# A change to a kernel

A Trainium2 kernel in raw Bass. Each change is traced through the code before it is run; then its result is given, and at the end why.

## The inputs

From the reference program:

~~~python
kernel_name = 'mk_gnn_preln_d4_gnn_r32_772ee2'
~~~

The reference program's inputs, by name, type and shape:

~~~text
x: float32 [3125, 96]
src: int32 [53125]
dst: int32 [53125]
edge_attr_4: float32 [53125, 4]
L0_gnn_W_in: float32 [96, 96]
L0_gnn_b_in: float32 [96]
L0_gnn_gcn_W: float32 [3, 96, 96]
L0_gnn_gcn_b: float32 [3, 96]
L0_gnn_W_out: float32 [96, 96]
L0_gnn_b_out: float32 [96]
L1_gnn_W_node: float32 [96, 96]
L1_gnn_b_node: float32 [96]
L1_gnn_g_node: float32 [96]
L1_gnn_beta_node: float32 [96]
L1_gnn_W_edge: float32 [4, 96]
L1_gnn_b_edge: float32 [96]
L1_gnn_g_edge: float32 [96]
L1_gnn_beta_edge: float32 [96]
L1_gnn_W_msg: float32 [288, 96]
L1_gnn_b_msg: float32 [96]
L1_gnn_g_msg: float32 [96]
L1_gnn_beta_msg: float32 [96]
L2_gnn_W: float32 [96, 96]
L2_gnn_att_src: float32 [96]
L2_gnn_att_dst: float32 [96]
L2_gnn_bias: float32 [96]
L3_gnn_Wl: float32 [96, 96]
L3_gnn_bl: float32 [96]
L3_gnn_Wr: float32 [96, 96]
L3_gnn_gamma: float32 [96]
L3_gnn_beta: float32 [96]
~~~

## The kernel

This version passes the check below. Parts that the changes do not touch are left out, as marked.

~~~python
import concourse.bass as bass
import numpy as np
from concourse import mybir
from contextlib import ExitStack
DT = mybir.dt
ALU = mybir.AluOpType
ACT = mybir.ActivationFunctionType
AX = mybir.AxisListType
N, E, D, DE = 3125, 53125, 96, 4
P = 125
B = N // P
T = E // P
W = 20
NWIN = -(-N // W)
NPAD = N + 1
U = 12
S = -(-(T + NWIN - 1) // U) * U
# ... lines 18 to 21 left out
RC, RR = 5, T // 5
ROUND = 12582912.0
G = 5
NG = B // G
STAT_GROUPS = [(i * 2000, 4, 500) for i in range(26)] + [(52000, 3, 375)]
STAT_AT = {l * 7 * B + 8 + 16 * i: 9 * l + i for l in range(3) for i in range(9)}
PB = [(b * 500, min(500, N - b * 500)) for b in range(7)]
DST = PB[-1:] + PB[:-1]
NCH = T // G
BY_PE = 5
GROUPS = (NCH - BY_PE) // 4
SHARES = ((0, 7), (7, 13), (13, 19), (19, B))
HOT_SLOTS = 14
# ... lines 35 to 40 stand in the diff
STEPS = [(k, i) for k in range(len(DST)) for i in range(B)]
LEAD = 8
SLOTS = 6
ESLOTS = 3
# ... lines 45 to 47 left out
def build_program(nc, x, dst_tiles, src_tiles, dst_lanes, dst_runs, src_runs, src_last_steps, edge_attr_T, weights_T,
# ... lines 49 to 51 left out
    with ctx:
        def sb(name, shape, dt):
            return ctx.enter_context(nc.sbuf_tensor(name, shape, dt))
        def sem(name):
            return ctx.enter_context(nc.semaphore(name))
# ... lines 57 to 61 left out
                assert at[0] <= region.shape[1], at[0]
                return piece
            return take
        P_dram = nc.dram_tensor("src_part", [N, D], fp32).ap()
# ... lines 66 to 71 stand in the diff
        CT = sb("counts_T", [P, B, NPAD], fp16)
        CT_words = CT[:, :, :].rearrange("p b n -> p (b n)").bitcast(fp32)
        NWORDS = B * NPAD // 2
        CT_own = [CT[:, :, :].rearrange("p b n -> p (b n)")[:, 0:(B - 1) * (NPAD + P)].rearrange("p (b w) -> p b w", b=B - 1)[:, :, 0:P],
                  CT[:, B - 1:B, (B - 1) * P:B * P]]
        SETUP = 12600
        X = sb("X", [P, B, D], fp32)
        AR = sb("arena", [128, 9125], fp32)
# ... lines 80 to 83 left out
        ROWS = sb("node_row_params", [P, 4, D], fp32)
# ... lines 85 to 90 left out
        bn_rows = sb("bn_rows", [P, 2, D], fp32)
# ... lines 92 to 97 left out
        rows = take(1, 8 * T).rearrange("p (r t) -> p r t", r=8)
        rows_i = take(1, 2 * T).bitcast(i32).rearrange("p (r t) -> p r t", r=2)
# ... lines 100 to 117 left out
        run_ring = take(P, 2 * T).bitcast(i32).rearrange("p (r t) -> p r t", r=2)
# ... lines 119 to 127 left out
        X_words = X[:, :, :].rearrange("p b c -> p (b c)")
# ... lines 129 to 131 left out
        iota_n = X[:, :, :].rearrange("p b c -> p (b c)").bitcast(i16)[:, 0:3126]
# ... lines 133 to 136 left out
        same = take(P, T)
        QB = take(P, 2 * G * D).rearrange("p (s k c) -> p s k c", s=2, k=G)
        take(P, 4 * G)
        Z = take(P, 4 * G * D).rearrange("p (s k c) -> p s k c", s=4, k=G)
        dst_last = take(P, 1).bitcast(i32)
# ... lines 142 to 148 stand in the diff
        TAILS = AR[0:P, 6450:8850].rearrange("p (b c) -> p b c", c=D)
        CT_lent = CT[:, LENT:B, 0:N]
        take = carver(CT_words[:, LENT * NPAD // 2:])
        ea = take(DE + 1, 4 * G * P).rearrange("p (s w) -> p s w", s=4)
        RE = take(D, 2 * G * P).rearrange("p (s w) -> p s w", s=2)
        PH = take(P, B * D).bitcast(fp16).rearrange("p (s b c) -> p s b c", s=2, c=D)
        src_idx = take(P, T).bitcast(i32)
        NF = CT_words[:, NWORDS - B * D:].rearrange("p (b c) -> p b c", c=D)
# ... lines 157 to 175 left out
        dst_first = sb("dst_first", [P, 1], i32)
        H = AR[0:P, 0:2400].rearrange("p (b c) -> p b c", c=D)
# ... lines 178 to 181 left out
        maxima = take(P, len(PB))
# ... lines 183 to 187 left out
        Y = AR[0:P, 2400:4800].rearrange("p (b c) -> p b c", c=D)
# ... lines 189 to 192 left out
        TMP = [AR[0:P, 6000 + n0:6000 + n0 + nn // P * D].rearrange("p (b c) -> p b c", c=D) for n0, nn in PB]
        PS = ctx.enter_context(nc.psum_tensor("PS", [128, 4096], fp32))
        PT = [PS[:, 1024 * k:1024 * k + 640].rearrange("p (k c) -> p k c", c=128) for k in range(2)]
        PO = [PS[:, 2048 + 1024 * k:2048 + 1024 * k + 640].rearrange("p (k c) -> p k c", c=128) for k in range(2)]
        psR = [PS[0:P, 1024 * k:1024 * k + 640].rearrange("p (k c) -> p k c", c=128)[:, :, 0:D] for k in (1, 2)]
        psE = PT[0][0:D, :, 0:P]
        msg_sq = PS[0:P, 3584:3584 + G * D]
        psF = [PS[0:D, 512 * k:512 * k + 512] for k in (4, 5, 6, 7)]
        psF_all = PS[0:D, 2048:4096].rearrange("p (t n) -> p t n", t=4)
        POA = [PS[:, 512 * k:512 * k + 512].rearrange("p (k c) -> p k c", c=128) for k in (2, 3)]
        gathered = PS[0:D, 3072:3572]
        psLow = [PS[:, 512 * k:512 * k + 512] for k in (4, 5)]
        slots = [PS[0:P, 512 * k:512 * k + B * W] for k in range(BANKS)]
        PSO = [PS[0:D + 1, 512 * k:512 * k + 512] for k in range(2)]
        EXPS = [PS[0:P, 512 * k:512 * k + 512] for k in range(2, 5)]
        side = PS[0:P, 2560:3072]
        lin_row, abs_row = PS[0:P, 3072:3584], PS[0:P, 3584:4096]
# ... lines 210 to 214 left out
            sem("att_cols"), sem("max_step"), sem("acc_T"), sem("terms_ready"), sem("row_psum"), sem("row_sbuf"))
        abs_done, att_added, exp_done, w_done, att_psum = (
            sem("abs_done"), sem("att_added"), sem("exp_done"), sem("w_done"), sem("att_psum"))
        out_sbuf, out_T, out_read = sem("out_sbuf"), sem("out_T"), sem("out_read")
# ... lines 219 to 224 stand in the diff
        src_hots, src_hots_used, by_pe_ready, y_free = (
            sem("src_hots"), sem("src_hots_used"), sem("by_pe_ready"), sem("y_free"))
        attr_ones, sq_read = sem("attr_ones"), sem("sq_read")
        ld_attr = [sem(f"ld_attr{k}") for k in range(2)]
        ea_ones, stat_pre, feat_here, stat_sums = sem("ea_ones"), sem("stat_pre"), sem("feat_here"), sem("stat_sums")
# ... lines 230 to 235 left out
        pq_ready, p_stored, q_stored, q_first, d_scattered = (
            sem("pq_ready"), sem("p_stored"), sem("q_stored"), sem("q_first"), sem("d_scattered"))
        pre_psum, pre_relu, src_in, z_ready, q_step, s_step, y_done, sq_done, sq_summed, rpart_psum = (
            sem("pre_psum"), sem("pre_relu"), sem("src_in"), sem("z_ready"), sem("q_step"), sem("s_step"), sem("y_done"),
            sem("sq_done"), sem("sq_summed"), sem("rpart_psum"))
        last_idx, last_here, tails_hot, lanes_iota = sem("last_idx"), sem("last_here"), sem("tails_hot"), sem("lanes_iota")
        ld_dst, ld_last, node_part_done, layer_done = sem("ld_dst"), sem("ld_last"), sem("node_part_done"), sem("layer_done")
# ... lines 243 to 266 left out
        def before(it, c, end=NCH):
            return not isinstance(it, int) or 4 * it + c < end
        ld_edges, ld_rows, ld_w, ld_x, ld_p = sem("ld_edges"), sem("ld_rows"), sem("ld_w"), sem("ld_x"), sem("ld_p")
# ... lines 270 to 279 left out
        prod_psum, prod_used = sem("prod_psum"), sem("prod_used")
        top_ready = sem("top_ready")
        split_ready, agg_psum, agg_sbuf = sem("split_ready"), sem("agg_psum"), sem("agg_sbuf")
        var_ready, std_ready = sem("var_ready"), sem("std_ready")
# ... lines 284 to 288 left out
        def _(sp):
# ... lines 290 to 293 left out
            with nc.allow_non_contiguous_dma(reason="the last dst of each run"):
                sp.dma_start(run_last, dst_runs[:, T - 1:T]).then_inc(ld_edges, 16)
# ... lines 296 to 299 left out
            for k, row in enumerate((11, 12, 13, 4)):
                sp.dma_start(ROWS[:, k, :], bias_rows[row:row + 1, :].to_broadcast([P, D])).then_inc(ld_p, 16)
# ... lines 302 to 306 left out
            sp.dma_start(X[:, :, :], x.rearrange("(b p) c -> p b c", p=P)).then_inc(ld_x, 16)
# ... lines 308 to 310 left out
            sp.dma_start(CT_dram, CT_lent).then_inc(ct_stored, 16)
# ... lines 312 to 327 left out
            for k in range(4):
                sp.dma_start(ROWS[:, k, :], bias_rows[14 + k:15 + k, :].to_broadcast([P, D])).then_inc(ld_p, 16)
            sp.dma_start(dst_sb, dst_runs).then_inc(ld_dst, 16)
            sp.wait_ge(pq_ready, 1)
            sp.dma_start(Q_dram.rearrange("(b p) c -> p b c", p=P), H).then_inc(q_stored, 16)
            sp.wait_ge(pq_ready, 2)
            sp.dma_start(P_dram.rearrange("(b p) c -> p b c", p=P), Y).then_inc(p_stored, 16)
            sp.wait_ge(ea_ones, 1)
            sp.dma_start(src_idx, src_runs).then_inc(ld_idx, 16)
            def load_attr(it, c):
                (slot, used), i = ring(it, c, 4), it * 4 + c
                reach(sp, pre_psum, i - 3)
                sp.dma_start(ea[0:DE, slot, :], edge_attr_T[:, bass.ds(i * (G * P), G * P)]).then_inc(ld_ea[slot], 16)
            def load_dst(it, c):
                slot, i = c % 2, it * 4 + c
                if isinstance(i, int) and i == 0:
                    sp.wait_ge(y_free, 1)
                    sp.wait_ge(d_scattered, 16 * B)
                    with nc.allow_non_contiguous_dma(reason="the last dst of each run"):
                        sp.dma_start(dst_last, dst_runs[:, T - 1:T]).then_inc(ld_last, 16)
# ... lines 348 to 356 left out
            def traffic(it, c):
# ... lines 358 to 363 left out
                if c == BY_PE - 1:
                    load_src(1)
                if c >= 2:
# ... lines 367 to 374 stand in the diff
            store((NCH - 9) // 4, 8)
# ... lines 376 to 381 stand in the diff
                sp.dma_start(ROWS[:, k, :], bias_rows[row:row + 1, :].to_broadcast([P, D])).then_inc(ld_p, 16)
            sp.wait_ge(layer_done, 3)
            for k in range(2):
                sp.dma_start(ROWS[:, k, :], bias_rows[21 + k:22 + k, :].to_broadcast([P, D])).then_inc(ld_p, 16)
            for g in range(NG):
                sp.wait_ge(out_ready, g + 1)
                sp.dma_start(out.rearrange("(b p) c -> p b c", p=P)[:, G * g:G * g + G, :], X[:, G * g:G * g + G, :]
                             ).then_inc(stored, 16)
            sp.wait_ge(stored, 16 * NG)
        @block.gpsimd
        def _(pool):
# ... lines 393 to 406 left out
            pool.tensor_scalar(below[:, 0, 0:N], iota_n[:, 0:N], run_last, None, ALU.is_ge).then_inc(runs_below, 1)
            pool.tensor_scalar(below[:, 1, 0:N], iota_n[:, 0:N], run_last, None, ALU.is_gt).then_inc(runs_below, 1)
# ... lines 409 to 413 left out
            for q in range(2):
                for b in range(B):
                    n = q * B + b
                    if n >= 2:
                        pool.wait_ge(runs_counted, n - 1)
# ... lines 419 to 428 stand in the diff
            pool.wait_ge(q_stored, 16)
            pool.wait_ge(q_step, 1)
# ... lines 431 to 437 stand in the diff
                reach(pool, s_step, (i - 3) * G)
                reach(pool, sq_done, i - 3)
                for k in range(G if i < BY_PE else G - 1):
# ... lines 441 to 448 left out
            pool.wait_ge(last_idx, 1)
            for b in range(B):
                pool.indirect_dma_start(out=H[:, b, :], out_offset=None, in_=S_dram,
# ... lines 452 to 461 left out
        def _(dve):
            chain = [0]
            def link(ins):
                chain[0] += 1
                ins.then_inc(dve_chain, 1)
                dve.wait_ge(dve_chain, chain[0])
# ... lines 468 to 473 left out
            floor_div(r_w1[:, T - 1:T], rows_i[:, 1, T - 1:T], W)
            link(dve.tensor_tensor(r_d[:, 0:T - 1], r_w0[:, 1:T], r_w0[:, 0:T - 1], ALU.subtract))
            link(dve.tensor_tensor(r_d[:, T - 1:T], r_w1[:, T - 1:T], r_w0[:, T - 1:T], ALU.subtract))
# ... lines 477 to 480 left out
            link(dve.tensor_tensor(r_o, r_o, iota_s[0:1, 0:T], ALU.add))
            link(dve.memset(r_next, 30000.0))
            link(dve.tensor_copy(r_next[:, 0:T - 1], r_o[:, 1:T]))
# ... lines 484 to 496 left out
            link(dve.tensor_copy(cols, PS[0:RR, 0:3 * RC].rearrange("p (r c) -> p r c", r=3)))
# ... lines 498 to 506 left out
            link(dve.tensor_scalar(upto_pos[:, :, :], PS[0:P, 3584:3584 + 2 * B].rearrange("p (q b) -> p q b", q=2), float(P - 1), None, ALU.min))
# ... lines 508 to 510 left out
            HALF = S // 2
            dve.wait_ge(step_tables, 1)
            for h in range(2):
                s = slice(h * HALF, (h + 1) * HALF)
                ps = [PS[0:P, (4 * h + q) * 512:(4 * h + q) * 512 + HALF] for q in range(4)]
                link(dve.tensor_copy(keyL[:, s], ps[0]))
                link(dve.tensor_tensor(wrow[:, s], ps[3], iota_s[:, s], ALU.add))
                link(dve.tensor_tensor(trow[:, s], ps[1], wrow[:, s], ALU.subtract))
                link(dve.scalar_tensor_tensor(keyR[:, s], trow[:, s], float(B * W), ps[2], ALU.mult, ALU.add))
            dve.engine_nop().then_inc(step_tables_used, 1)
# ... lines 521 to 527 left out
            dve.engine_nop().then_inc(win_tables, 1)
            dve.wait_ge(step_counts, 1)
            dve.tensor_scalar(steps_upto, PS[0:1, 7 * 512:7 * 512 + 2 * P], 0.5, 0.5 * S + 1.0, ALU.mult, ALU.add).then_inc(win_tables, 1)
            dve.wait_ge(win_iota, 1)
            dve.wait_ge(slot_free, BANKS)
            for s in range(S):
# ... lines 534 to 536 left out
                dve.tensor_scalar(onehotL[:, r, :], iota_w[:, 0:P], keyL[:, s:s + 1], None, ALU.is_equal)
                dve.tensor_scalar(onehotR[r], iota_w[:, :], keyR[:, s:s + 1], None, ALU.is_equal).then_inc(onehots, 1)
            dve.wait_ge(runs_counted, 2 * B)
            link(dve.tensor_scalar(counted, counted, 0.5, 0.5 * T, ALU.mult, ALU.add))
            link(dve.scalar_tensor_tensor(upto_pos[:, :, :], upto_pos[:, :, :], float(T),
# ... lines 542 to 547 left out
            dve.engine_nop().then_inc(ct_done, 1)
            n_prod, n_chain = [0], [0]
# ... lines 550 to 553 left out
            def rsqrt(v):
                n_chain[0] += 1
                dve.wait_ge(std_ready, n_chain[0])
                link(dve.reciprocal(v, v))
            def products(use):
                for g in range(NG):
                    dve.wait_ge(prod_psum, n_prod[0] + 1)
                    use(slice(G * g, G * g + G), PO[n_prod[0] % 2][0:P, :, 0:D], g)
                    n_prod[0] += 1
                dve.wait_ge(prod_used, n_prod[0])
            def deviations(bl, nb):
                link(dve.tensor_reduce(lnm[:, bl], X[:, bl, :], AX.X, ALU.add))
                link(dve.tensor_scalar(lnm[:, bl], lnm[:, bl], -1.0 / D, None, ALU.mult))
                link(dve.tensor_tensor(H[:, bl, :], X[:, bl, :], over_blocks(lnm[:, bl], nb), ALU.add))
                link(dve.tensor_tensor(Y[:, bl, :], H[:, bl, :], H[:, bl, :], ALU.mult))
                link(dve.tensor_reduce(lnv[:, bl], Y[:, bl, :], AX.X, ALU.add))
            def layer_norm(known=False, signal=True):
# ... lines 571 to 574 left out
                for g in range(NG):
                    bl = slice(G * g, G * g + G)
                    ins = dve.scalar_tensor_tensor(H[:, bl, :], H[:, bl, :], 0.0, over_blocks(lnv[:, bl], G), ALU.max, ALU.mult)
# ... lines 578 to 581 left out
            def blocks_of(k):
                n0, nn = PB[k]
                return slice(n0 // P, (n0 + nn) // P), nn // P
            def scaled(k):
                bl, nb = blocks_of(k)
                link(dve.tensor_tensor(TMP[k], H[:, bl, :], over_blocks(dinv[:, bl], nb), ALU.mult))
                link(dve.tensor_reduce(maxima[:, k:k + 1], TMP[k].rearrange("p b c -> p (b c)"), AX.X, ALU.max))
            def find_scale():
                link(dve.tensor_reduce(top, maxima, AX.X, ALU.max))
                dve.tensor_scalar(top_spread, ones[:, :], top, None, ALU.mult).then_inc(top_ready, 1)
                dve.wait_ge(prod_psum, n_prod[0] + 1)
                dve.tensor_reduce(top, POA[n_prod[0] % 2][0:P, 0, 0:P], AX.X, ALU.max).then_inc(prod_used, 1)
                n_prod[0] += 1
                dve.wait_ge(prod_used, n_prod[0])
# ... lines 596 to 601 left out
            def split(scale, scaled_first):
                reach(dve, agg_psum, len(PB) * n_split[0])
                n_split[0] += 1
                for k in range(len(PB)):
                    bl, nb = blocks_of(k)
                    v = TMP[k] if scaled_first else H[:, bl, :]
                    link(dve.tensor_scalar(SPL[:, 0, bl, :], v, scale, None, ALU.mult))
                    dve.scalar_tensor_tensor(SPL[:, 1, bl, :], v, scale, SPL[:, 0, bl, :], ALU.mult, ALU.subtract
                                             ).then_inc(split_ready, 1)
            def summed_products(use):
                for k in range(len(PB)):
                    bl, nb = blocks_of(k)
                    dve.wait_ge(prod_psum, n_prod[0] + 1)
                    use(k, bl, nb, POA[n_prod[0] % 2][0:P, 0:nb, 0:D])
                    n_prod[0] += 1
                dve.wait_ge(prod_used, n_prod[0])
# ... lines 618 to 621 left out
            def to_h(bl, ps, g):
                dve.tensor_scalar(H[:, bl, :], ps, 0.0, None, ALU.max).then_inc(prod_used, 1)
            products(to_h)
            dve.wait_ge(ld_p, 16 * 4)
            for k in range(len(PB)):
                scaled(k)
            for l in range(3):
                find_scale()
                split(half_scale, True)
                if l == 1:
                    link(dve.tensor_tensor(X[:, :, :], X[:, :, :], over_nodes(ROWS[:, 3:4, :]), ALU.add))
                def conv(k, bl, nb, ps):
                    dve.tensor_tensor(TMP[k], ps, over_blocks(dinv_unscaled[:, bl], nb), ALU.mult).then_inc(prod_used, 1)
                    dve.wait_ge(prod_used, n_prod[0] + 1)
                    link(dve.tensor_tensor(TMP[k], TMP[k], over_nodes(ROWS[:, l:l + 1, :], nb), ALU.add))
                    ins = dve.scalar_tensor_tensor(H[:, bl, :], TMP[k], 0.0, H[:, bl, :], ALU.max, ALU.add)
                    if k == len(PB) - 1 and l == 2:
# ... lines 639 to 647 left out
            link(dve.tensor_reduce(ecols[:, 3:5], esum[:, :, :], AX.X, ALU.add))
            link(dve.tensor_scalar(ecols[:, 3:5], ecols[:, 3:5], 1.0 / E, None, ALU.mult))
# ... lines 650 to 658 left out
            def to_x(bl, ps, g):
                dve.tensor_tensor(X[:, bl, :], ps, X[:, bl, :], ALU.add).then_inc(prod_used, 1)
                dve.wait_ge(prod_used, n_prod[0] + 1)
                deviations(bl, G)
            products(to_x)
            dve.engine_nop().then_inc(layer_done, 1)
            dve.wait_ge(edge_const_psum, 1)
            dve.wait_ge(ld_w, 144)
# ... lines 667 to 680 stand in the diff
                link(dve.tensor_tensor(v, v, over_nodes(mean), ALU.subtract))
# ... lines 682 to 689 stand in the diff
                    bl = slice(G * g, G * g + G)
                    link(dve.tensor_tensor(v[:, bl, :], v[:, bl, :], over_nodes(scale, G), ALU.mult))
                    link(dve.tensor_tensor(v[:, bl, :], v[:, bl, :], over_nodes(beta, G), ALU.add))
                    use(bl)
            def copy_to(t):
# ... lines 695 to 725 stand in the diff
            dve.wait_ge(prod_used, n_prod[0])
            link(dve.tensor_scalar(top, top, 1.0e-30, None, ALU.max))
            link(dve.tensor_scalar(top.bitcast(i32), top.bitcast(i32), EXPONENT, None, ALU.bitwise_and))
            link(dve.tensor_scalar(p_scales[:, 1:2], top, 2.0 ** -14, None, ALU.mult))
            link(dve.reciprocal(p_scales[:, 0:1], p_scales[:, 1:2]))
# ... lines 731 to 745 stand in the diff
                    reach(dve, src_hots, g * B)
                    if isinstance(g, int):
                        dve.wait_ge(d_scattered, 16 * B)
                    dve.tensor_copy(src_16, src_32).then_inc(src_read, 1)
# ... lines 750 to 752 left out
                for b in range(b0, b1):
                    dve.tensor_scalar(src_hot[hot_slot(q, b)], src_16, node_id[:, b:b + 1], None, ALU.is_equal).then_inc(src_hots, 1)
            def step_q(it, c, k):
# ... lines 756 to 760 left out
                dve.wait_ge(q_step, i * G + k)
                dve.scalar_tensor_tensor(QB[:, slot, k, :], prev, same[:, bass.ds(i * G + k, 1)], Dr[:, slot, k, :],
                                         ALU.mult, ALU.add).then_inc(q_step, 1)
            def step_s(it, c, k):
# ... lines 765 to 773 left out
                dve.scalar_tensor_tensor(SO[:, slot, k, :], prev, same[:, bass.ds(i * G + k, 1)], y,
                                         ALU.mult, ALU.add).then_inc(s_step, 1)
            def edge_step(it, c):
# ... lines 777 to 794 left out
                dve.wait_ge(q_step, i * G + G)
                dve.wait_ge(src_in, i + 1)
                dve.tensor_tensor(z, z, QB[:, c % 2, :, :], ALU.add).then_inc(z_ready, 1)
            chunks(dve, edge_step)
            for k in range(G):
                step_s((NCH - 9) // 4, 8, k)
# ... lines 801 to 807 stand in the diff
            link(dve.tensor_scalar(lnv[:, :], node_id[:, :], node_id[:, 0:1], None, ALU.subtract))
            link(dve.tensor_scalar(lnv[:, :], lnv[:, :], lnm[:, 0:1], -1.0, ALU.subtract, ALU.mult))
            dve.wait_ge(st_s[1], 16 * (NCH // 2))
            for b in range(B):
                dve.tensor_scalar(tail_hot[b], iota_f, lnv[:, b:b + 1], None, ALU.is_equal).then_inc(tails_hot, 1)
# ... lines 813 to 825 stand in the diff
            rsqrt(scale)
            link(dve.tensor_tensor(scale, scale, ROWS[:, 2, :], ALU.mult))
            link(dve.tensor_tensor(msq, mean, scale, ALU.mult))
            link(dve.tensor_tensor(mean, ROWS[:, 3, :], msq, ALU.subtract))
            link(dve.tensor_tensor(H, H, over_nodes(bn_rows[:, 1:2, :]), ALU.mult))
            link(dve.tensor_tensor(X[:, :, :], X[:, :, :], H, ALU.add))
            link(dve.tensor_tensor(H, over_blocks(deg[:, :]), over_nodes(bn_rows[:, 0:1, :]), ALU.mult))
            link(dve.tensor_tensor(X[:, :, :], X[:, :, :], H, ALU.add))
            dve.engine_nop().then_inc(layer_done, 1)
            layer_norm()
            dve.wait_ge(ld_p, 16 * 12)
            dve.wait_ge(ld_w, 240)
            for k in range(2):
                link(dve.tensor_tensor(W3[:, :], WT[0:D, 0, :], ROWS[0:D, k, :], ALU.mult))
                link(dve.tensor_reduce(ecols[:, k:k + 1], W3[:, :], AX.X, ALU.add))
            dve.engine_nop().then_inc(att_w, 1)
            def to_hs(bl, ps, g):
                logit_parts = PO[n_prod[0] % 2][0:P, :, D:D + 2]
                for k, col in enumerate((a_src, a_dst)):
                    dve.tensor_copy(col[:, bl], logit_parts[:, :, k:k + 1].rearrange("p b o -> p (b o)"))
                dve.tensor_copy(HS[:, bl, 0:D], ps).then_inc(prod_used, 1)
            products(to_hs)
            link(dve.memset(HS[:, :, D:D + 1], 1.0))
            link(dve.tensor_reduce(ends[:, 0:1], a_src, AX.X, ALU.max))
            link(dve.tensor_reduce(ends[:, 1:2], a_src, AX.X, ALU.min))
            link(dve.tensor_scalar(ends[:, 1:2], ends[:, 1:2], -1.0, None, ALU.mult))
            dve.engine_nop().then_inc(ends_ready, 1)
# ... lines 853 to 856 left out
            link(dve.tensor_reduce(ends, lin_row[:, 0:2 * P].rearrange("p (r n) -> p r n", r=2), AX.X, ALU.max))
# ... lines 858 to 875 left out
            def dst_terms(k):
# ... lines 877 to 880 left out
                link(dve.tensor_reduce(top, PSA[:, 0:nc_, 0:P], AX.X, ALU.max))
# ... lines 882 to 892 left out
            def normalized(k):
# ... lines 894 to 899 left out
                dve.tensor_tensor(OX[:, 0:nc_, :], OX[:, 0:nc_, :], over_nodes(ROWS[:, 2:3, :], nc_), ALU.add).then_inc(ox_ready, 1)
            def add_attention(k):
# ... lines 902 to 904 left out
                link(dve.tensor_tensor(X[:, bl, :], X[:, bl, :], OX[:, 0:nn // P, :], ALU.add))
# ... lines 906 to 925 left out
            dve.engine_nop().then_inc(layer_done, 1)
            layer_norm(signal=False)
            for k in range(len(PB)):
                bl, nb = blocks_of(k)
                link(dve.tensor_scalar(SPB[:, bl, 0:D], H[:, bl, :], LN_SCALE, None, ALU.mult))
                dve.scalar_tensor_tensor(SPB[:, bl, D:2 * D], H[:, bl, :], LN_SCALE, SPB[:, bl, 0:D], ALU.mult, ALU.subtract
                                         ).then_inc(split_ready, 1)
            dve.engine_nop().then_inc(h_ready, 1)
            link(dve.tensor_scalar(lnm[:, :], deg[:, :], 1.0, LN_SCALE, ALU.max, ALU.mult))
            link(dve.reciprocal(lnm[:, :], lnm[:, :]))
            def own_part(bl, ps, g):
                dve.tensor_tensor(H[:, bl, :], ps, over_nodes(ROWS[:, 3:4, :], G), ALU.add).then_inc(prod_used, 1)
            products(own_part)
            def mean_part(k, bl, nb, ps):
                dve.tensor_tensor(TMP[k], ps, over_blocks(lnm[:, bl], nb), ALU.mult).then_inc(prod_used, 1)
                dve.wait_ge(prod_used, n_prod[0] + 1)
                link(dve.tensor_tensor(H[:, bl, :], TMP[k], H[:, bl, :], ALU.add))
            summed_products(mean_part)
            dve.wait_ge(ld_p, 16 * 14)
            batch_norm(H, Y, ROWS[:, 0:1, :], ROWS[:, 1:2, :],
                       use=lambda bl: dve.scalar_tensor_tensor(X[:, bl, :], H[:, bl, :], 0.0, X[:, bl, :], ALU.max, ALU.add
                                                               ).then_inc(out_ready, 1))
        @block.tensor
        def _(pe):
            pe.wait_ge(step_rows, 1)
            pe.wait_ge(pool_consts, 8)
            for k, r in enumerate((5, 6, 7)):
                for c in range(RC):
                    last = pe.matmul(PS[0:RR, k * RC + c:k * RC + c + 1], rows[:, r, c * RR:(c + 1) * RR], ones[0:1, 0:1],
# ... lines 955 to 957 left out
            for q in range(2):
                for b in range(B):
                    last = pe.matmul(PS[0:P, 3584 + q * B + b:3584 + q * B + b + 1], below[:, q, b * P:(b + 1) * P], ones_b, start=True, stop=True)
            last.then_inc(runs_below_sum, 1)
            pe.wait_ge(tile_tables, 1)
            HALF = S // 2
            for h in range(2):
                for q in range(4):
                    if h == 1 and q == 3:
                        pe.wait_ge(run_rows_known, 1)
                    for c in range(RC):
                        last = pe.matmul(PS[0:P, (4 * h + q) * 512:(4 * h + q) * 512 + HALF], tq[:, q, c, :],
# ... lines 970 to 973 left out
            for q in range(2):
                last = pe.matmul(PS[0:1, 7 * 512 + q * P:7 * 512 + (q + 1) * P], upto_col[:, q:q + 1], ident[:, :], start=True, stop=True)
# ... lines 976 to 982 left out
            for g in range(S // U):
# ... lines 984 to 986 left out
                for j in range(U):
# ... lines 988 to 992 left out
                    pe.matmul(PS[0:P, bass.ds(regs[j], B * W)], onehotL[:, hot(s), :], onehotR[hot(s)], start=False, stop=True,
# ... lines 994 to 996 left out
            def transposes(grouped=False):
                pe.wait_ge(prod_used, n_prod[0]) if n_prod[0] else None
                for g in range(NG):
# ... lines 1000 to 1004 left out
                    for k in range(G):
                        last = pe.transpose(PT[n_t[0] % 2][0:D, k, 0:P], H[:, g * G + k, :], ident[:, :])
# ... lines 1007 to 1009 left out
            def products(w, rows_in, more=None):
                for g in range(NG):
                    if n_prod[0] >= 2:
                        pe.wait_ge(prod_used, n_prod[0] - 1)
                    for k in range(G):
                        n0 = (g * G + k) * P
                        last = pe.matmul(PO[n_prod[0] % 2][0:P, k, 0:D], TB[0:rows_in, n0:n0 + P], WT[0:rows_in, w, :],
                                         start=True, stop=True)
                        if more is not None:
                            last = pe.matmul(PO[n_prod[0] % 2][0:P, k, D:D + 2], TB[0:D, n0:n0 + P], more, start=True, stop=True)
                    last.then_inc(prod_psum, 1)
                    n_prod[0] += 1
# ... lines 1022 to 1028 left out
            def edge_sums(w, layer=None):
                done = len(PB) * n_agg[0]
                n_agg[0] += 1
                def src_block(k, b, first=False, final=False):
                    n0, nn = PB[k]
                    for s in range(2):
                        last = pe.matmul(PS[0:D, 512 * (k % 2):512 * (k % 2) + nn],
# ... lines 1036 to 1039 left out
                def product(k):
                    n0, nn = PB[k]
                    pe.wait_ge(agg_sbuf, done + k + 1)
                    reach(pe, prod_used, n_prod[0] - 1)
# ... lines 1044 to 1046 left out
                    last.then_inc(prod_psum, 1)
                    n_prod[0] += 1
                for k in range(len(PB)):
                    reach(pe, agg_sbuf, done + k - 1)
                    for b in range(B):
# ... lines 1052 to 1058 left out
                        if layer is not None and (layer * len(PB) + k) * B + b in STAT_AT:
                            feature_matmuls(STAT_AT[(layer * len(PB) + k) * B + b])
                product(len(PB) - 1)
            def packed_sums():
                done = len(PB) * n_agg[0]
                def main(k, b):
                    n0, nn = PB[k]
                    if k == 0 and b % 4 == 0:
                        pe.wait_ge(split_ready, done + b // 4 + 1)
                    return pe.matmul(PS[:, 512 * (k % 2):512 * (k % 2) + nn], SPB[:, b, 0:128], CT[:, b, n0:n0 + nn],
                                     start=b == 0, stop=b == B - 1)
                def rest(k, b):
                    n0, nn = PB[k]
# ... lines 1072 to 1074 left out
                def product(k):
                    n0, nn = PB[k]
                    pe.wait_ge(agg_sbuf, done + 2 * k + 2)
                    reach(pe, prod_used, n_prod[0] - 1)
# ... lines 1079 to 1083 left out
                    last.then_inc(prod_psum, 1)
                    n_prod[0] += 1
                for k in range(len(PB)):
# ... lines 1087 to 1090 left out
                    if k == 0:
                        pe.wait_ge(prod_used, n_prod[0])
# ... lines 1093 to 1101 left out
                product(len(PB) - 1)
# ... lines 1103 to 1107 left out
            products(0, D + 1)
            for l in range(3):
                pe.wait_ge(top_ready, l + 1)
                reach(pe, prod_used, n_prod[0] - 1)
                pe.matmul(POA[n_prod[0] % 2][0:P, 0, 0:P], top_spread, ident[:, :], start=True, stop=True).then_inc(prod_psum, 1)
# ... lines 1113 to 1116 left out
            products(4, D)
            pe.wait_ge(edge_const, 1)
            pe.matmul(PS[0:D + 1, 0:D], tcol, W3[:, :], start=True, stop=True).then_inc(edge_const_psum, 1)
            transposes(grouped=True)
# ... lines 1121 to 1138 stand in the diff
                pe.wait_ge(ld_ea[slot], used * 16 + 16)
                reach(pe, pre_relu, i)
                for k in range(G):
                    last = pe.matmul(psE[:, k, :], eW[0:DE + 1, :], ea[:, slot, k * P:(k + 1) * P], start=True, stop=True)
# ... lines 1143 to 1163 left out
            def add_squares(it, c):
# ... lines 1165 to 1167 left out
                pe.matmul(msg_sq, ones[:, :], Y2, start=first, stop=True, skip_group_check=True).then_inc(sq_summed, 1)
# ... lines 1169 to 1176 left out
            pe.wait_ge(y_free, 1)
# ... lines 1178 to 1180 left out
            pe.wait_ge(s_step, T)
            pe.wait_ge(sq_read, 1)
            for g in range(NG):
                pe.wait_ge(tails_hot, G * (g + 1))
                if g >= 2:
                    pe.wait_ge(prod_used, n_prod[0] - 1)
                for k in range(G):
# ... lines 1188 to 1193 stand in the diff
            pe.wait_ge(att_w, 1)
            products(0, D, more=ecols[:, 0:2])
            pe.wait_ge(prod_used, n_prod[0])
            def transposed_max(k):
# ... lines 1198 to 1240 left out
            products(1, D)
            packed_sums()
            sums_over_lanes(0, 1)
        @block.scalar
        def _(act):
            n_t, n_prod, n_agg, n_var = [0], [0], [0], [0]
            def root(v):
                n_var[0] += 1
                act.wait_ge(var_ready, n_var[0])
                act.activation(v, v, ACT.Sqrt).then_inc(std_ready, 1)
            def transposes():
                if n_prod[0]:
                    act.wait_ge(prod_psum, n_prod[0])
                for g in range(NG):
# ... lines 1255 to 1258 left out
            def ones_row():
                act.activation(TB[D:D + 1, :], ones[D:D + 1, 0:1].to_broadcast([1, N]), ACT.Copy).then_inc(tb_ones, 1)
            def feature_sums(i):
# ... lines 1262 to 1264 left out
                act.activation(v, v, ACT.Relu, accum_out=esum[:, 0, i:i + 1]).then_inc(feat_here, 1)
                act.wait_ge(feat_here, i + 1)
                if i == 0:
                    act.activation(ecols[:, 2:3], esum[:, 0, 0:1], ACT.Copy, scale=-1.0 / (tiles * n)).then_inc(edge_shift, 1)
                    act.wait_ge(edge_shift, 1)
                act.activation(v, v, ACT.Square, bias=ecols[:, 2:3], accum_out=esum[:, 1, i:i + 1]).then_inc(stat_sums, 1)
            def agg_out(layer=None):
                for k, (n0, nn) in enumerate(PB):
                    if layer is not None:
                        first = (layer * len(PB) + k) * B
# ... lines 1275 to 1278 left out
                    act.activation(TB[0:D, n0:n0 + nn], PS[0:D, 512 * (k % 2):512 * (k % 2) + nn], ACT.Copy).then_inc(agg_sbuf, 1)
                    n_agg[0] += 1
            def count_row(n):
                act.wait_ge(run_rows_here[n % 2], n // 2 * 16 + 16)
                act.activation(run_ring[:, n % 2, :], run_ring[:, n % 2, :], ACT.Sign, bias=node_edge[:, n:n + 1],
                               scale=-1.0, accum_out=counted[:, n:n + 1]).then_inc(runs_counted, 1)
            def clear(k):
                act.activation(slots[k], ones[0:P, 0:1].to_broadcast([P, B * W]), ACT.Copy, scale=0.0).then_inc(slot_free, 1)
            act.wait_ge(step_tables_used, 1)
            for q in range(2):
                act.activation(wsign[q], wrow, ACT.Sign, bias=node_edge[:, q:q + 1], scale=-1.0, accum_out=upto_col[:, q:q + 1]
# ... lines 1290 to 1293 left out
            for w in range(NWIN):
# ... lines 1295 to 1299 left out
                n = min(W, N - w * W)
# ... lines 1301 to 1312 left out
            root(dinv[:, :])
            root(lnv[:, :])
            ones_row()
            transposes()
            n_prod[0] += NG
            for l in range(3):
                agg_out(l)
                n_prod[0] += len(PB) + 1
            root(ecols[:, 4:5])
            transposes()
            ones_row()
# ... lines 1324 to 1331 stand in the diff
                reach(act, rpart_psum, i - 1)
                act.activation(RE[:, c % 2, :].rearrange("p (k n) -> p k n", k=G), psE, ACT.Relu).then_inc(pre_relu, 1)
            def edge_step(it, c):
# ... lines 1335 to 1338 left out
                if share is not None and share[1] == 3:
# ... lines 1340 to 1342 left out
                    act.activation(by_pe, gathered, ACT.Copy, scale=p_scales[0:D, 1:2]).then_inc(by_pe_ready, 1)
                act.wait_ge(z_ready, i + 1)
                act.activation(y, y, ACT.Relu).then_inc(y_done, 1)
                act.wait_ge(y_done, i + 1)
                reach(act, sq_summed, i)
# ... lines 1348 to 1353 stand in the diff
            transposes()
            n_prod[0] += NG
            def rows_to_sbuf(k):
# ... lines 1357 to 1401 left out
            root(lnv[:, :])
            transposes()
            for k, (n0, nn) in enumerate(PB):
                act.wait_ge(agg_psum, n_agg[0] + 1)
                reach(act, prod_psum, n_prod[0] + NG + k - 1)
                act.activation(TB_all[:, n0:n0 + nn], PS[:, 512 * (k % 2):512 * (k % 2) + nn], ACT.Copy).then_inc(agg_sbuf, 1)
                act.activation(low_rest[:, k % 2, 0:nn], psLow[k % 2][:, 0:nn], ACT.Copy).then_inc(agg_sbuf, 1)
                n_agg[0] += 1
            root(bn_rows[:, 1:2, :])
def layout(i):
# ... lines 1412 to 1415 left out
    weights = [i["L0_gnn_W_in"].T, *(i[gcn + "W"][k].T for k in range(3)), i["L0_gnn_W_out"].T, i["L1_gnn_W_node"],
               i["L1_gnn_W_msg"][0:D], i["L1_gnn_W_msg"][D:2 * D], i["L2_gnn_W"], i["L3_gnn_Wr"].T, i["L3_gnn_Wl"].T]
# ... lines 1418 to 1421 left out
    return dict(x=c(i["x"]), dst_tiles=c(i["dst"].reshape(T, P)), src_tiles=c(i["src"].reshape(T, P)),
                dst_lanes=c(i["dst"].reshape(T, P).T), dst_runs=c(i["dst"].reshape(P, T)),
                src_runs=c(i["src"].reshape(P, T)),
                src_last_steps=c(i["src"].reshape(P, T).T[G - 1::G].reshape(1, NCH * P)[:, np.r_[0:NCH * P, 0:4 * P]]),
                edge_attr_T=c(i["edge_attr_4"].reshape(P, T, DE).transpose(2, 1, 0).reshape(DE, E)),
# ... lines 1427 to 1429 left out
def kernel(**inputs):
# ... lines 1431 to 1434 left out
    tensors = {name: nc.dram_tensor(name, a.shape, mybir.dt.from_np(a.dtype), kind="ExternalInput").ap()
               for name, a in arrays.items()}
    out = nc.dram_tensor("out", (N, D), mybir.dt.float32, kind="ExternalOutput").ap()
    build_program(nc, **tensors, out=out)
    return run_bass_kernel_spmd(nc, [arrays], core_ids=[0]).results[0]["out"]
~~~

## The check

Each version is built for the chip and then run in the instruction-level simulator with its race detector on. The run must end, and the outputs must be finite and agree with the reference within bounds. A version can fail by a data race, a semaphore race, a deadlock, NaN or inf, wrong values, a read of memory that it has not written, or a refusal by the build. The simulator fills memory that was never written with NaN and refuses most reads of bytes that still belong to an earlier tile.

## Change 1, to the kernel above

~~~diff
--- before.py
+++ after.py
@@ -35,6 +35,7 @@
 LENT = 19
 ZW = 340
 ZERO_GROUPS = T * D // ZW // 5
+EDGE_PRODUCTS = 2 * NG + 3 * (len(PB) + 1)
 LN_EPS = 1e-5
 BN_EPS = 1e-5
 WEIGHT_BOUND = 1.0e30
@@ -66,6 +67,7 @@
         Q_dram = nc.dram_tensor("dst_part", [N, D], fp32).ap()
         F_dram = nc.dram_tensor("dst_part_at_first_edge", [E, D], fp32).ap()
         S_dram = nc.dram_tensor("running_sums", [E, D], fp32).ap()
+        NF_dram = nc.dram_tensor("node_part", [N, D], fp32).ap()
         CT_dram = nc.dram_tensor("lent_counts", [P, B - LENT, N], fp16).ap()
         F_runs = F_dram.rearrange("(p j) c -> p j c", p=P)
         S_runs = S_dram.rearrange("(p j) c -> p j c", p=P)
@@ -142,7 +144,7 @@
         iota_f = squares[:, 500:500 + P]
         Y2 = squares[:, 0:G * D]
         take(P, G * D)
-        msq = same[:, 0:D]
+        sq_row, msq = same[:, 0:D], same[:, 105:105 + D]
         dst_sb = QB[:, :, :, :].rearrange("p s k c -> p (s k c)")[:, 0:T].bitcast(i32)
         tail_hot = [AR[0:P, w:w + P] for w in [*range(2400, 2400 + 4 * P, P), *range(3605, 3605 + 11 * P, P),
                                                *range(5150, 5150 + 10 * P, P)]]
@@ -219,6 +221,7 @@
         ox_ready, tanh_done = sem("ox_ready"), sem("tanh_done")
         d_zero = [sem(f"d_zero{k}") for k in range(5)]
         zeros_set = sem("zeros_set")
+        nf_stored, nf_back = sem("nf_stored"), sem("nf_back")
         ct_done, ct_stored, ct_back = sem("ct_done"), sem("ct_stored"), sem("ct_back")
         split_p, src_loaded, src_read = sem("split_p"), sem("src_loaded"), sem("src_read")
         last_rows = sem("last_rows")
@@ -367,8 +370,10 @@
                     store(it, c - 2)
             for c in range(3):
                 load_attr(0, c)
+            sp.wait_ge(prod_used, EDGE_PRODUCTS + 3 * NG + 1)
+            sp.dma_start(NF_dram.rearrange("(b p) c -> p b c", p=P), NF).then_inc(nf_stored, 16)
             load_dst(0, 0)
-            sp.wait_ge(node_part_done, 1)
+            sp.wait_ge(nf_stored, 16)
             load_src(0)
             chunks(sp, traffic)
             store((NCH - 9) // 4, 7)
@@ -376,6 +381,8 @@
             sp.wait_ge(src_loaded, 16 * (GROUPS + 1))
             sp.wait_ge(src_hots_used, GROUPS * B)
             sp.wait_ge(rpart_psum, NCH)
+            sp.dma_start(NF, NF_dram.rearrange("(b p) c -> p b c", p=P)).then_inc(nf_back, 16)
+            sp.wait_ge(node_part_done, 1)
             sp.dma_start(CT_lent, CT_dram).then_inc(ct_back, 16)
             sp.wait_ge(layer_done, 2)
             for k, row in enumerate((18, 19, 20, 9)):
@@ -419,10 +426,12 @@
                     pool.indirect_dma_start(out=run_ring[:, n % 2, :], out_offset=None, in_=dst_runs,
                                             in_offset=bass.IndirectOffsetOnAxis(ap=row_of[:, q, b:b + 1].bitcast(u32), axis=0)
                                             ).then_inc(run_rows_here[n % 2], 16)
-            pool.wait_ge(pq_ready, 1)
+            pool.wait_ge(last_idx, 1)
             for k in range(5):
                 pool.wait_ge(d_zero[k], 16 * ZERO_GROUPS)
             for b in range(B):
+                if b % G == 0:
+                    pool.wait_ge(prod_used, EDGE_PRODUCTS + b // G + 1)
                 pool.indirect_dma_start(out=F_dram, out_offset=bass.IndirectOffsetOnAxis(ap=row_of[:, 0, b:b + 1].bitcast(u32), axis=0),
                                         in_=H[:, b, :], in_offset=None, bounds_check=E - 1, oob_is_err=False
                                         ).then_inc(d_scattered, 16)
@@ -431,7 +440,7 @@
             pool.indirect_dma_start(out=QB[:, 0, 0, :], out_offset=None, in_=Q_dram,
                                     in_offset=bass.IndirectOffsetOnAxis(ap=dst_first[:, :].bitcast(u32), axis=0)).then_inc(q_first, 16)
             pool.wait_ge(p_stored, 16)
-            pool.wait_ge(pq_ready, 3)
+            pool.wait_ge(prod_psum, EDGE_PRODUCTS + 3 * NG + 1)
             pool.wait_ge(ld_idx, 16)
             for i in range(NCH):
                 slot = i % 4
@@ -667,14 +676,12 @@
             link(dve.tensor_scalar(W3[:, :], W3[:, :], s_(4), None, ALU.mult))
             link(dve.tensor_tensor(WT[D:D + 1, 7, :], WT[D:D + 1, 7, :], PS[D:D + 1, 0:D], ALU.add))
             layer_norm(known=True)
-            def relu_to_y(bl, ps, g):
-                dve.tensor_scalar(NF[:, bl, :], ps, 0.0, None, ALU.max).then_inc(prod_used, 1)
             n_bn = [0]
             def sum_nodes(v, row):
                 dve.tensor_reduce(row, v.rearrange("p b c -> p c b"), AX.X, ALU.add).then_inc(y_ready, 1)
                 n_bn[0] += 1
                 dve.wait_ge(bn_sum, n_bn[0])
-            def batch_norm(v, square, gamma, beta, use, then=None):
+            def batch_norm(v, square, gamma, beta, use):
                 mean, scale = bn_rows[:, 0:1, :], bn_rows[:, 1:2, :]
                 sum_nodes(v, bn_rows[:, 0, :])
                 link(dve.tensor_scalar(mean, PS[0:P, 0:D].unsqueeze(1), 1.0 / N, None, ALU.mult))
@@ -682,8 +689,6 @@
                 link(dve.tensor_tensor(square, v, v, ALU.mult))
                 sum_nodes(square, bn_rows[:, 1, :])
                 dve.tensor_scalar(scale, PS[0:P, 0:D].unsqueeze(1), 1.0 / N, BN_EPS, ALU.mult, ALU.add).then_inc(var_ready, 1)
-                if then:
-                    then()
                 rsqrt(scale)
                 link(dve.tensor_tensor(scale, scale, gamma, ALU.mult))
                 for g in range(NG):
@@ -695,31 +700,29 @@
                 def use(bl, ps, g):
                     dve.tensor_copy(t[:, bl, :], ps).then_inc(prod_used, 1)
                 return use
-            dve.wait_ge(ct_stored, 16)
-            dve.memset(ea, 1.0).then_inc(ea_ones, 1)
-            dve.wait_ge(ld_dst, 16)
-            link(dve.tensor_copy(dst_first[:, :], dst_sb[:, 0:1]))
-            dve.tensor_tensor(same[:, 1:T], dst_sb[:, 1:T], dst_sb[:, 0:T - 1], ALU.is_equal).then_inc(q_step, 1)
             link(dve.tensor_scalar(lnm[:, :], deg[:, :], 0.5, 1.0e6, ALU.is_lt, ALU.mult))
             link(dve.tensor_tensor(lnm[:, :], lnm[:, :], upto_pos[:, 1, :], ALU.add))
             link(dve.tensor_copy(row_of[:, 0, :], lnm[:, :]))
             link(dve.tensor_scalar(lnm[:, :], upto_pos[:, 0, :], 1.0, 0.0, ALU.subtract, ALU.max))
             dve.tensor_copy(row_of[:, 1, :], lnm[:, :]).then_inc(last_idx, 1)
             dve.wait_ge(last_idx, 1)
+            products(copy_to(H))
+            dve.engine_nop().then_inc(pq_ready, 1)
+            dve.wait_ge(ct_stored, 16)
+            dve.memset(ea, 1.0).then_inc(ea_ones, 1)
+            dve.wait_ge(ld_dst, 16)
+            link(dve.tensor_copy(dst_first[:, :], dst_sb[:, 0:1]))
+            dve.tensor_tensor(same[:, 1:T], dst_sb[:, 1:T], dst_sb[:, 0:T - 1], ALU.is_equal).then_inc(q_step, 1)
             floor_div(lnm[:, :], upto_pos[:, 0, :], T)
             link(dve.tensor_scalar(lnm[:, :], lnm[:, :], -float(T), None, ALU.mult))
             link(dve.tensor_tensor(lnm[:, :], lnm[:, :], upto_pos[:, 0, :], ALU.add))
             link(dve.tensor_scalar(lnm[:, :], lnm[:, :], 0.5, None, ALU.is_gt))
             link(dve.tensor_scalar(valid[:, :], deg[:, :], 0.5, None, ALU.is_gt))
             link(dve.tensor_tensor(valid[:, :], valid[:, :], lnm[:, :], ALU.mult))
-            products(copy_to(H))
-            dve.engine_nop().then_inc(pq_ready, 1)
             products(copy_to(Y))
             dve.engine_nop().then_inc(pq_ready, 1)
             link(dve.tensor_reduce(top, Y.rearrange("p b c -> p (b c)"), AX.X, ALU.max, apply_absolute_value=True))
             dve.tensor_scalar(top_spread, ones[:, :], top, None, ALU.mult).then_inc(top_ready, 1)
-            products(relu_to_y)
-            dve.engine_nop().then_inc(pq_ready, 1)
             dve.wait_ge(prod_psum, n_prod[0] + 1)
             dve.tensor_reduce(top, PO[n_prod[0] % 2][0:P, 0, 0:P], AX.X, ALU.max).then_inc(prod_used, 1)
             n_prod[0] += 1
@@ -731,15 +734,9 @@
             link(dve.tensor_scalar(PH[:, 0, :, :], Y, p_scales[:, 0:1], None, ALU.mult))
             link(dve.scalar_tensor_tensor(PH[:, 1, :, :], Y, p_scales[:, 0:1], PH[:, 0, :, :], ALU.mult, ALU.subtract))
             dve.engine_nop().then_inc(split_p, 1)
-            dve.wait_ge(ld_p, 16 * 8)
+            n_prod[0] += NG
             dve.wait_ge(p_stored, 16)
-            def squares_summed():
-                dve.wait_ge(std_ready, n_chain[0] + 1)
-                dve.engine_nop().then_inc(y_free, 1)
-            batch_norm(NF, Y, ROWS[:, 0:1, :], ROWS[:, 1:2, :],
-                       use=lambda bl: link(dve.tensor_tensor(X[:, bl, :], X[:, bl, :], NF[:, bl, :], ALU.add)),
-                       then=squares_summed)
-            dve.engine_nop().then_inc(node_part_done, 1)
+            dve.engine_nop().then_inc(y_free, 1)
             def hots_of(g, q):
                 if q == 0:
                     dve.wait_ge(src_loaded, g * 16 + 16)
@@ -801,7 +798,7 @@
             mean, scale = bn_rows[:, 0, :], bn_rows[:, 1, :]
             dve.wait_ge(s_step, T)
             dve.wait_ge(sq_summed, NCH)
-            dve.tensor_reduce(scale, msg_sq.rearrange("p (k c) -> p c k", k=G), AX.X, ALU.add).then_inc(sq_read, 1)
+            dve.tensor_reduce(sq_row, msg_sq.rearrange("p (k c) -> p c k", k=G), AX.X, ALU.add).then_inc(sq_read, 1)
             dve.wait_ge(lanes_iota, 1)
             dve.wait_ge(ld_last, 16)
             link(dve.tensor_copy(lnm[:, 0:1], dst_last))
@@ -813,13 +810,18 @@
             def tails(bl, ps, g):
                 dve.tensor_copy(TAILS[:, bl, :], ps).then_inc(prod_used, 1)
             products(tails)
+            dve.wait_ge(ld_p, 16 * 8)
+            dve.wait_ge(nf_back, 16)
+            batch_norm(NF, Y, ROWS[:, 0:1, :], ROWS[:, 1:2, :],
+                       use=lambda bl: link(dve.tensor_tensor(X[:, bl, :], X[:, bl, :], NF[:, bl, :], ALU.add)))
+            dve.engine_nop().then_inc(node_part_done, 1)
             dve.wait_ge(last_here, 16 * B)
             link(dve.tensor_tensor(H, H, over_blocks(valid[:, :]), ALU.mult))
             link(dve.tensor_tensor(H, H, TAILS, ALU.add))
             sum_nodes(H, mean)
             dve.wait_ge(sq_read, 1)
-            link(dve.tensor_copy(mean, PS[0:P, 0:D]))
-            link(dve.tensor_scalar(bn_rows[:, :, :], bn_rows[:, :, :], 1.0 / E, None, ALU.mult))
+            link(dve.tensor_scalar(mean, PS[0:P, 0:D], 1.0 / E, None, ALU.mult))
+            link(dve.tensor_scalar(scale, sq_row, 1.0 / E, None, ALU.mult))
             link(dve.tensor_tensor(msq, mean, mean, ALU.mult))
             link(dve.tensor_tensor(scale, scale, msq, ALU.subtract))
             dve.tensor_scalar(scale, scale, 0.0, BN_EPS, ALU.max, ALU.add).then_inc(var_ready, 1)
@@ -1121,18 +1123,17 @@
             pe.wait_ge(tb_ones, 2)
             products(7, D + 1)
             products(6, D)
-            products(5, D + 1)
             pe.wait_ge(top_ready, 4)
             pe.wait_ge(prod_used, n_prod[0] - 1)
             pe.matmul(PO[n_prod[0] % 2][0:P, 0, 0:P], top_spread, ident[:, :], start=True, stop=True).then_inc(prod_psum, 1)
             n_prod[0] += 1
+            products(5, D + 1)
             n_bn = [0]
             def sums_over_lanes(*rows):
                 for r in rows:
                     n_bn[0] += 1
                     pe.wait_ge(y_ready, n_bn[0])
                     pe.matmul(PS[0:P, 0:D], ones[:, :], bn_rows[:, r, :], start=True, stop=True).then_inc(bn_sum, 1)
-            sums_over_lanes(0, 1)
             pe.wait_ge(prod_used, n_prod[0])
             def pre(it, c):
                 (slot, used), i = ring(it, c, 4), it * 4 + c
@@ -1188,6 +1189,8 @@
                     last = pe.matmul(PO[n_prod[0] % 2][0:P, k, 0:D], tail_hot[g * G + k], SO[:, 0, G - 1, :], start=True, stop=True)
                 last.then_inc(prod_psum, 1)
                 n_prod[0] += 1
+            pe.wait_ge(prod_used, n_prod[0])
+            sums_over_lanes(0, 1)
             sums_over_lanes(0)
             transposes(grouped=True)
             pe.wait_ge(ld_w, 240)
@@ -1324,8 +1327,13 @@
             n_prod[0] += NG
             root(lnv[:, :])
             transposes()
-            n_prod[0] += 3 * NG + 1
-            root(bn_rows[:, 1:2, :])
+            n_prod[0] += 2 * NG + 1
+            act.wait_ge(ct_stored, 16)
+            for g in range(NG):
+                act.wait_ge(prod_psum, n_prod[0] + 1)
+                act.wait_ge(prod_used, n_prod[0])
+                act.activation(NF[:, G * g:G * g + G, :], PO[n_prod[0] % 2][0:P, :, 0:D], ACT.Relu).then_inc(prod_used, 1)
+                n_prod[0] += 1
             def features(it, c):
                 i = it * 4 + c
                 act.wait_ge(pre_psum, i + 1)
@@ -1348,6 +1356,7 @@
                 act.activation(Y2, y, ACT.Square).then_inc(sq_done, 1)
             features(0, 0)
             chunks(act, edge_step)
+            root(bn_rows[:, 1:2, :])
             root(bn_rows[:, 1, :])
             n_prod[0] += NG
             root(lnv[:, :])
~~~

### Trace

1. Hunks in order.
- `EDGE_PRODUCTS = 2 * NG + 3 * (len(PB) + 1)`: constant.
- `NF_dram`: new DRAM tensor.
- `sq_row, msq`: two slices of `same`.
- `nf_stored, nf_back`: new semaphores.
- SP start: waits for `prod_used`, stores NF, and gates `load_src(0)` on `nf_stored`.
- SP end: reloads NF, then waits `node_part_done` before the CT restore.
- Pool: the scatter of H waits on `last_idx` and on `prod_used` per group; `pq_ready` 3 becomes a `prod_psum` wait.
- DVE: `relu_to_y` and `then` go; `row_of` and `products(copy_to(H))` come earlier; the node batch norm moves behind the tails.
- PE: `products(5, D + 1)` moves behind the maximum product; `sums_over_lanes(0, 1)` moves behind the tails.
- ACT: writes NF with Relu; `root(bn_rows[:, 1:2, :])` moves behind the chunks.

2. Product counts. NG = 5 and len(PB) = 7, so EDGE_PRODUCTS = 10 + 24 = 34. PE issues products(0) = 5, three layers of 1 + 7 = 24, and products(4) = 5: 34. Then product 7 is 35..39, product 6 is 40..44, the maximum is 45, and product 5 is 46..50. SP and Pool wait for 34 + 15 + 1 = 50, which matches. Pool at b = 0 waits for 35, at b = 10 for 37, at b = 20 for 39; each is the DVE copy of that group into H. These counts agree.

3. `prod_used` now has two incrementers. Could one stand in for the other? ACT enters its loop with n_prod = 34 + 11 = 45 and waits `prod_psum` 46 and `prod_used` 45, so its first increment follows DVE's forty-fifth. It then waits 46, 47, 48, 49 on its own. DVE's `dve.wait_ge(prod_used, n_prod[0])` at 45 can only be met by DVE's own reads. DVE adds NG, giving 50, and its next increment comes in `tails` after prod_psum 51. PE reaches that only behind `pe.wait_ge(prod_used, n_prod[0])` at 50. The semaphore holds.

4. PO banks. The maximum has n = 44, PO[0]; the first of product 5 has n = 45, PO[1], and waits for 44. The second, n = 46, uses PO[0] and waits for 45, the read of the maximum. ACT reads PO[n % 2] with the same parity. `msg_sq` shares bank 7 with PO[1], and PE's wait for 50 precedes the edge loop. ACT reading PSUM and writing fp32 to SBUF is legal.

5. NF's bytes. NWORDS = 25 * 1563 = 39075, so NF is words 36675..39075. The visible takes from 29697 are ea 2500, RE 1250, PH 2400, src_idx 425, ending at 36272. NF is inside the lent counts, and ACT waits `ct_stored` 16 before writing. SP stores it after prod_used 50, and `load_src(0)` waits `nf_stored`. The overlay declared in left-out lines is thus held off where it follows `src_loaded`. The reload waits for `src_loaded`, `src_hots_used` and `rpart_psum`.

6. Does the new end deadlock? SP: NF reload, `node_part_done`, CT restore. DVE waits `ld_p` 128 (issued earlier) and `nf_back` 16, then needs two `bn_sum` from PE, which gives them after the tails, and one root from ACT after its chunks. None needs the CT restore. Order of sums is (0, 1), then 0, the same on both sides; the roots also come in DVE's order.

7. `sq_row`. It must outlive the tail one-hots and Y. The visible takes give same 425, QB 960, 20, then Z 1920. TAILS starts at 6450; if that is Z's start, QB is 5470 and same is 5045. Then sq_row is 5045..5141: above Y's end at 4800, and between the one-hot ranges ending at 4980 and starting at 5150. msq starts at 5150 and is written after the tails. That fits exactly, which supports the reconstruction.

8. Batch norm now writes `square` = Y = AR 2400..4800 late. What still uses those bytes? The one-hots there are read by PE, finished by `prod_psum` of each tail group. PE also reads `SO[:, 0, G - 1, :]` then. With same at 5045, QB, Z and TAILS above, the room for SO in the arena is 2400..5045. `tail_hot` deliberately leaves out 2900..3605, wide enough for one 480-word slot plus something else. SO's own take is left out, so this location is inferred.

9. Who else reads SO slot 0? The final chunk is i = 84, slot 0: `store((NCH - 9) // 4, 8)` on SP is a DMA from SO to S_dram, incrementing `st_s[0]`. DVE before the one-hots waits only `st_s[1]` for 16 * 42, consistent with overwriting slot 1 and sparing slot 0. Formerly DVE touched nothing in Y before `dve.wait_ge(last_here, 16 * B)`, whose gathers read S_dram after the stores.

10. In the new order `link(dve.tensor_tensor(square, v, v, ALU.mult))` runs before that `last_here` wait. Do its waits cover the last store?
- `nf_back`: SP issues the NF reload after the store, with waits on `src_loaded`, `src_hots_used` and `rpart_psum` between; none is `st_s[0]`. By the Trainium skill's page on DMA, two DMAs on one queue are not ordered in completion.
- `bn_sum`, `prod_psum`, `ld_p`: none comes from the store.
- `lanes_iota`: Pool's lines there are left out, so whether it stands behind a wait for `st_s[0]` cannot be seen. DVE's separate wait for `st_s[1]` just after it suggests not.
So the square pass can write SO slot 0 while the last store still reads it: a write against an unordered DMA read.

11. Remaining places. H is still the gather's target and batch norm does not touch H. `bn_rows` rows are rewritten only after `bn_sum`. Row 1's old square sum now sits in sq_row, scaled by 1/E at the end, the same arithmetic. `y_free` follows the linked PH reads and `p_stored`. The early scatter reads H, which only Q's store also reads. These show no fault.

12. Weighing. Counts, PSUM parity, values and progress look right. The weak place is the Y write ahead of `last_here`, with no visible wait for the slot-0 store of chunk 84. Left-out lines could still move SO or order it through `lanes_iota`. The forecast is a data race between the last running-sum store and the batch norm's squares.

Verdict before the run: it fails with a data race (chance of passing: 40 in 100).

### Result

The version passed the check. It also gave the right result on a Trainium2 chip.

## Why change 1 passed

A near version failed with a semaphore race:

~~~text
SemaphoreRace: Activation (I-17133) increments semaphore 216:prod_used from 45 to 46 and is not ordered after DVE (I-5068)'s wait for it >= 45, which can be met by DVE (I-5066) (incremented it to 45) and also by this update: on hardware the wait may pass after either.
~~~

From that version to this one:

~~~diff
--- before.py
+++ after.py
@@ -1332,4 +1332,5 @@
             for g in range(NG):
                 act.wait_ge(prod_psum, n_prod[0] + 1)
+                act.wait_ge(prod_used, n_prod[0])
                 act.activation(NF[:, G * g:G * g + G, :], PO[n_prod[0] % 2][0:P, :, 0:D], ACT.Relu).then_inc(prod_used, 1)
                 n_prod[0] += 1
~~~

The place where the near version broke is `prod_used`, which ACT now increments as well as DVE. PE's maximum product is the forty-fifth, and DVE's read of it raises the count from 44 to 45. DVE then waits for 45. PE's first group of `products(5, D + 1)` goes to the other PO buffer and needs only `prod_used` 44, so `prod_psum` can reach 46 before DVE has read the maximum.

In the near version ACT waited only for `prod_psum`. Its increment could therefore be the one that made 45, and DVE's wait could pass on it. The message names this: DVE (I-5068)'s wait for 45 "can be met by DVE (I-5066)" and also by Activation (I-17133).

The added `act.wait_ge(prod_used, n_prod[0])` starts at 45, so DVE's increment always comes first. Later trips wait for 46 to 49, which are ACT's own counts. The rule, that an increment which a wait did not count, and which could meet it in place of one that it counted, must be ordered after that wait or after the increments that it counted, is the one behind the message. The 44, 45 and 46 come from the code.

The trace in hindsight. Step 10 went wrong. It dismissed `nf_back` because DMAs on one queue are "not ordered in completion". The hazard was DVE writing SBUF that the last store only reads. The Trainium skill's DMA page says that, within one queue of one engine, a later descriptor's completion guarantees that an earlier one has finished reading, though not writing.

The store and `sp.dma_start(NF, NF_dram.rearrange("(b p) c -> p b c", p=P))` are both issued from SP, in that order. Both appear to have 125 as their slowest dimension, so by that page each uses k = 5, the same lowest-numbered engines. `dve.wait_ge(nf_back, 16)` stands before the `batch_norm` that writes Y, so it likely covers the store's read. How the race detector modelled this is not shown.

Step 10 also read the separate `st_s[1]` wait as evidence about `lanes_iota`, which it is not. Step 8's place for SO was an inference too. Step 9 was wrong that DVE formerly touched nothing in Y before `dve.wait_ge(last_here, 16 * B)`: it already wrote the one-hots of `tail_hot` at 2400..2900 and from 3605 on, inside Y, and only the gap 2900..3605 was spared. Step 3 was right and closed the near version's fault.

To carry over. When a second engine starts to increment a counting semaphore, check that each of its increments which a wait does not count is ordered behind that wait or behind the increments that the wait counted, not merely behind the producer. When a DVE write follows a DMA's read of SBUF, check whether a later DMA on the same queue and engines has been waited for, since its completion covers the earlier read.
